# A change to a kernel

A Trainium2 kernel in raw Bass. Each change is traced through the code before it is run; then its result is given, and at the end why.

## The inputs

From the reference program:

~~~python
kernel_name = 'mk_rec_standalone_d1_rec_r8_165e10'
~~~

The reference program's inputs, by name, type and shape:

~~~text
r_dense_x: float32 [2048, 13]
r_sparse_off: int32 [26, 2048]
L0_rec_sparse_idx: int32 [26, 2048]
L0_rec_emb_tables: float32 [26, 12500, 64]
L0_rec_W_bot0: float32 [13, 512]
L0_rec_b_bot0: float32 [512]
L0_rec_W_bot1: float32 [512, 256]
L0_rec_b_bot1: float32 [256]
L0_rec_W_bot2: float32 [256, 64]
L0_rec_b_bot2: float32 [64]
L0_rec_W_top0: float32 [415, 512]
L0_rec_b_top0: float32 [512]
L0_rec_W_top1: float32 [512, 256]
L0_rec_b_top1: float32 [256]
L0_rec_W_top2: float32 [256, 1]
L0_rec_b_top2: float32 [1]
~~~

## The kernel

This version passes the check below.

~~~python
from contextlib import ExitStack
import concourse.bass as bass
from concourse import mybir
F32 = mybir.dt.float32
BF16 = mybir.dt.bfloat16
F16 = mybir.dt.float16
I32 = mybir.dt.int32
ALU = mybir.AluOpType
ACT = mybir.ActivationFunctionType
AX = mybir.AxisListType
P = 128
T = 26
FEA = T + 1
ROWS = 12500
D = 64
B = 2048
NB = B // P
HALF = B // 2
STEPS = 2 * NB - 1
DENSE, H0, H1 = 13, 512, 256
Y0, Y1 = 512, 256
CH = 256
NCH = B // CH
HCH = CH // 2
QUAD = 4
NJ = (T + QUAD - 1) // QUAD
FPAD = 32
SUB = 4
UNITS = HCH // (SUB * QUAD)
GB = 2 * SUB * QUAD
BANK = 512
BEATS = 8
ROWS_LEFT = NB + NB // 2 - 1
LAG = NB - 2
def build(nc, off, idx, tables, xT, Wb0, bb0, Wb1, bb1, Wb2, bb2, Wt0, bt0, Wt1, bt1, Wt2, bt2, out):
    with ExitStack() as ctx:
        def sb(name, shape, dt=F32):
            return ctx.enter_context(nc.sbuf_tensor(name, shape, dt))
        def sem(name):
            return ctx.enter_context(nc.semaphore(name))
        featT = sb("featT", [P, FEA * HALF])
        wt0 = sb("wt0", [P, NJ, Y0])
        z = sb("z", [P, 2, NJ, 2, HCH])
        x_sb = sb("x_sb", [DENSE, B])
        staged = sb("staged", [P, 2, GB, FPAD])
        NR = NB * D
        loop = sb("loop", [P, 2 * NR + 16 * P + NR])
        ge_lo = sb("ge_lo", [P, NB, P], BF16)
        eq_hi = sb("eq_hi", [P, NB, NB], BF16)
        lt_hi = sb("lt_hi", [P, NB, NB], BF16)
        lo_all = sb("lo_all", [P, (T + 1) * NB], F16)
        hi_all = sb("hi_all", [P, (T + 1) * NB], F16)
        lo_slot = sb("lo_slot", [P, NB])
        idx_all = sb("idx_all", [P, (T + 2) * NB], I32)
        idx_slot = sb("idx_slot", [P, 2, NB], I32)
        seg = sb("seg", [P, 2, NB])
        k_row = sb("k_row", [1, T * 32], I32)
        ident = sb("ident", [P, P])
        iota_l = sb("iota_l", [P, P], BF16)
        ones = sb("ones", [P, P], BF16)
        zeros = sb("zeros", [P, P], BF16)
        iota_h = sb("iota_h", [P, NB])
        bag_base = sb("bag_base", [P, NB])
        wt2 = sb("wt2", [P, Y1 // P])
        bias = sb("bias", [P, 16])
        cb0, cb1, cb2, ct0, ct1, ct2 = 0, 4, 6, 7, 11, 13
        def parts(tile, *widths):
            at, found = 0, []
            for w in widths:
                found.append(tile[:, at:at + w])
                at += w
            return found
        rows, member, pooled = parts(loop, 2 * NR, 16 * P, NR)
        rows = rows.rearrange("p (a r) -> p a r", a=2)
        member = member.rearrange("p (s b) -> p s b", b=P)
        top0, top1, wt1, y_out = parts(loop, Y0 // P * CH, Y1 // P * CH, Y0 // P * Y1, 2 * CH)
        top0 = top0.rearrange("p (m c) -> p m c", c=CH)
        top1 = top1.rearrange("p (m c) -> p m c", c=CH)
        wt1 = wt1.rearrange("p (k n) -> p k n", n=Y1)
        early = z[:, :, :, :, :].rearrange("p s n h b -> p (s n h b)")
        wb0, wb1, wb2, hid0, hid1 = parts(early, H0, H0 // P * H1, H1 // P * D, H0 // P * CH, H1 // P * CH)
        wb1 = wb1.rearrange("p (k n) -> p k n", n=H1)
        wb2 = wb2.rearrange("p (k n) -> p k n", n=D)
        hid0 = hid0.rearrange("p (m c) -> p m c", c=CH)
        hid1 = hid1.rearrange("p (m c) -> p m c", c=CH)
        wb0 = wb0[0:DENSE, :]
        late = featT[:, (FEA - 8) * HALF:]
        TN = T * NB
        PW = STEPS + LAG
        (thr_raw, thr_i, lo_i, hi_i, idx_raw, idx_base, passed, block_end, k_of_step, k_int, off0, thr) = parts(
            late, B, TN, TN, TN, TN, TN, (NB - 1) * PW, NB, 32, 32, 1, B + 1)
        thr_raw, thr_i, lo_i, hi_i, idx_raw, idx_base, k_int = (
            x.bitcast(I32) for x in (thr_raw, thr_i, lo_i, hi_i, idx_raw, idx_base, k_int))
        thr_raw, passed, k_of_step, k_int, off0, thr = (x[0:T, :] for x in (thr_raw, passed, k_of_step, k_int, off0, thr))
        ps = ctx.enter_context(nc.psum_tensor("ps", [P, 8 * BANK], F32))
        def bank(n, k=1):
            return ps[:, n * BANK:(n + k) * BANK]
        COUNTS = bank(3)[:, 0:NB]
        ACC = (0, 4)
        off_in, idx_in, w_in, x_in = sem("off_in"), sem("idx_in"), sem("w_in"), sem("x_in")
        top_in = sem("top_in")
        consts_ready = sem("consts_ready")
        pool_step = sem("pool_step")
        dve_step = sem("dve_step")
        idx_ready = sem("idx_ready")
        thr_ready = sem("thr_ready")
        thr_turned = sem("thr_turned")
        digit_ready = sem("digit_ready")
        hot_ready = sem("hot_ready")
        counts_ready = sem("counts_ready")
        seg_ready = sem("seg_ready")
        kint_ready = sem("kint_ready")
        krow_in = sem("krow_in")
        slot_ready = sem("slot_ready")
        rows_in = [[sem(f"rows_in_{par}{h}") for h in "ab"] for par in ("even_", "odd_")]
        member_ready = sem("member_ready")
        member_used = sem("member_used")
        acc_read = sem("acc_read")
        turned = sem("turned")
        turned_read = sem("turned_read")
        mlp_made = sem("mlp_made")
        mlp_read = sem("mlp_read")
        pads_ready = sem("pads_ready")
        staged_ready = sem("staged_ready")
        gram_made = sem("gram_made")
        gram_act = sem("gram_act")
        gram_dve = sem("gram_dve")
        x_placed = sem("x_placed")
        top_made = sem("top_made")
        top_read = sem("top_read")
        out_done = [sem("out_done_a"), sem("out_done_b")]
        pool_held, dve_held, pe_held = sem("pool_held"), sem("dve_held"), sem("pe_held")
        block = ctx.enter_context(nc.Block())
        def stair_registers(engine_type, t):
            _, ks = nc.values_load_multi_w_load_instructions(
                k_row[0:1, bass.ds(t * 32, STEPS)], engines=(engine_type,), min_val=0, max_val=NB - 1,
                skip_runtime_bounds_check_because="k is a count of at most 15 blocks")
            return [nc.s_assert_within(k, max(0, s - NB + 1), min(NB - 1, s),
                                       skip_runtime_bounds_check_because="the staircase stays within the blocks")
                    for s, k in enumerate(ks)]
        def beat_steps(u):
            return range(4 * u, min(4 * u + 4, STEPS))
        def copy_unit(eng, copy, cs, done, unit):
            eng.wait_ge(gram_made, unit + 5)
            slot, par, col = (unit // UNITS) % 2, unit % 2, unit % UNITS * SUB * QUAD
            for c in cs:
                for m in range(QUAD):
                    n = len(range(1 + m, FEA, QUAD))
                    first = c * T + m
                    src = ps[32 * c:32 * c + 32, (4 + 2 * par) * BANK:(6 + 2 * par) * BANK].rearrange(
                        "p (h g j) -> p h g j", h=2, g=SUB)[:, :, :, first:first + (n - 1) * QUAD + 1:QUAD]
                    dst = z[32 * m:32 * m + 32, slot, 0:n, :, col + c:col + SUB * QUAD:QUAD]
                    last = copy(dst.rearrange("p n h g -> p h g n"), src)
            last.then_inc(done, 1)
        def stage_batch(batch):
            nc.vector.wait_ge(gram_made, 2 * batch + 2)
            by_bag = featT[:, :].rearrange("p (f b) -> p f b", f=FEA)
            nc.vector.tensor_copy(staged[:, batch % 2, :, 0:FEA],
                                  by_bag[:, :, batch * GB:(batch + 1) * GB].rearrange("p f b -> p b f")
                                  ).then_inc(staged_ready, 1)
        def gram_unit(unit):
            pe = nc.tensor
            if unit % 2 == 0:
                pe.wait_ge(staged_ready, unit // 2 + 1)
            pe.wait_ge(gram_act, unit + 1)
            pe.wait_ge(gram_dve, unit + 1)
            for g in range(SUB):
                for half in range(2):
                    b0 = SUB * QUAD * (unit % 2) + QUAD * g
                    four = staged[D * half:D * half + D, unit // 2 % 2, b0:b0 + QUAD, :]
                    at = (4 + 2 * (unit % 2) + half) * BANK + g * P
                    last = pe.matmul(ps[:, at:at + QUAD * T], four.rearrange("p b f -> p (b f)"),
                                     four[:, :, 1:FEA], start=True, stop=True)
            last.then_inc(gram_made, 1)
        MLP_TILES = (0, 1, 2, 3), (4, 5, 6)
        @block.sync
        def _(sp):
            sp.dma_start(idx_raw, idx).then_inc(idx_in, 16)
            sp.dma_start(thr_raw, off).then_inc(off_in, 16)
            sp.dma_start(x_sb[:, :], xT).then_inc(x_in, 16)
            sp.dma_start(wb0, Wb0).then_inc(x_in, 16)
            sp.dma_start(wb1, Wb1.rearrange("(k p) n -> p k n", p=P)).then_inc(x_in, 16)
            sp.dma_start(wb2, Wb2.rearrange("(k p) n -> p k n", p=P)).then_inc(x_in, 16)
            for col, vec, n, w in ((cb0, bb0, H0, P), (cb1, bb1, H1, P), (cb2, bb2, D, D),
                                   (ct0, bt0, Y0, P), (ct1, bt1, Y1, P), (ct2, bt2, 1, 1)):
                sp.dma_start(bias[0:w, col:col + n // w], vec).then_inc(w_in, 16)
            sp.dma_start(wt2[:, :], Wt2).then_inc(w_in, 16)
            sp.dma_start(wt0[:, :, :], Wt0).then_inc(w_in, 16)
            sp.wait_ge(kint_ready, 1)
            sp.dma_start(k_row[0:1, :].rearrange("a (t s) -> a t s", t=T), k_int).then_inc(krow_in, 16)
            sp.wait_ge(turned_read, T + 2)
            sp.dma_start(wt1, Wt1.rearrange("(k p) n -> p k n", p=P)).then_inc(top_in, 16)
            answer = out.rearrange("a (h c b) -> a c h b", h=2, c=NCH)
            for c in range(NCH):
                sp.wait_ge(top_read, 7 * (c + 1))
                sp.dma_start(answer[:, c], y_out[0:1, (c % 2) * CH:(c % 2 + 1) * CH].rearrange(
                    "a (h b) -> a h b", h=2)).then_inc(out_done[c % 2], 16)
            sp.wait_ge(out_done[0], 16 * NCH // 2)
            sp.wait_ge(out_done[1], 16 * NCH // 2)
        W_IN = 8 * 16
        @block.gpsimd
        def _(pool):
            g = nc.gpsimd
            small = dict(channel_multiplier=0, allow_small_or_imprecise_dtypes=True)
            g.iota(idx_base, [[ROWS, T], [0, NB]], base=0, channel_multiplier=0).then_inc(consts_ready, 1)
            g.memset(ident[:, :], 0.0).then_inc(pool_step, 1)
            pool.wait_ge(pool_step, 1)
            g.affine_select(out=ident[:, :], in_=ident[:, :], compare_op=ALU.not_equal, fill=1.0, base=0,
                            pattern=[[-1, P]], channel_multiplier=1).then_inc(consts_ready, 1)
            g.iota(block_end, [[P, NB]], base=P, **small).then_inc(consts_ready, 1)
            g.iota(iota_l[:, :], [[1, P]], base=0, **small).then_inc(consts_ready, 1)
            g.iota(iota_h[:, :], [[1, NB]], base=0, **small).then_inc(consts_ready, 1)
            g.iota(bag_base[:, :], [[P, NB]], base=0, **small).then_inc(consts_ready, 1)
            g.memset(ones[:, :], 1.0).then_inc(consts_ready, 1)
            g.memset(zeros[:, :], 0.0).then_inc(consts_ready, 1)
            g.memset(staged[:, :, :, :], 0.0).then_inc(pads_ready, 1)
            table_rows = tables.rearrange("t r d -> (t r) d")
            with pool.Fori(0, T // 2) as it:
                for par in range(2):
                    for h in range(2):
                        pool.wait_ge(slot_ready, 4 * it + 2 * par + h + 1)
                        pool.sem_inc(pool_held, 1)
                        for k in range(h * NB // 2, (h + 1) * NB // 2):
                            g.indirect_dma_start(
                                rows[:, par, k * D:(k + 1) * D], None, table_rows,
                                bass.IndirectOffsetOnAxis(ap=idx_slot[:, par, k:k + 1], axis=0),
                            ).then_inc(rows_in[par][h], 16)
        CONSTS = 8
        @block.vector
        def _(dve):
            v = nc.vector
            chain = [0]
            def link(ins):
                chain[0] += 1
                ins.then_inc(dve_step, 1)
                dve.wait_ge(dve_step, chain[0])
            dve.wait_ge(idx_in, 16)
            dve.wait_ge(consts_ready, 1)
            v.memset(idx_all[:, TN:], 0)
            v.tensor_tensor(idx_all[:, 0:TN], idx_raw, idx_base, ALU.add).then_inc(idx_ready, 1)
            v.memset(pooled, 0.0).then_inc(acc_read, 1)
            dve.wait_ge(off_in, 16)
            v.memset(lo_all[:, TN:], 0.0)
            v.memset(hi_all[:, TN:], 0.0)
            v.memset(thr[:, 0:1], 0.0)
            v.memset(thr[:, B:B + 1], float(B))
            v.tensor_copy(off0, thr_raw[:, 0:1])
            link(v.tensor_copy(thr[:, 1:B], thr_raw[:, 1:B]))
            s = B // 2
            while s:
                n = B // (2 * s)
                mid = thr[:, s:s + (n - 1) * 2 * s + 1:2 * s]
                left = thr[:, 0:(n - 1) * 2 * s + 1:2 * s]
                right = thr[:, 2 * s:2 * s + (n - 1) * 2 * s + 1:2 * s]
                link(v.tensor_tensor(mid, mid, left, ALU.max))
                link(v.tensor_tensor(mid, mid, right, ALU.min))
                s //= 2
            link(v.tensor_scalar(off0, off0, 0.0, None, ALU.max))
            v.tensor_tensor(thr[:, 0:1], off0, thr[:, 1:2], ALU.min).then_inc(thr_ready, 1)
            dve.wait_ge(consts_ready, CONSTS)
            table = passed.rearrange("p (k j) -> p k j", k=NB - 1)
            v.memset(table[:, :, 0:LAG + 1], 0.0)
            v.memset(table[:, :, LAG + NB:], 1.0)
            starts = thr[:, P:B:P].rearrange("p (k j) -> p k j", k=1).broadcast_to([T, NB - 1, NB - 1])
            ends = block_end[0:T, 0:NB - 1].rearrange("p (k j) -> p k j", j=1).broadcast_to([T, NB - 1, NB - 1])
            link(v.tensor_tensor(table[:, :, LAG + 1:LAG + NB], starts, ends, ALU.is_ge))
            diagonal = passed[:, LAG:LAG + (NB - 1) * (PW - 1)].rearrange("p (k s) -> p s k", k=NB - 1)
            v.memset(k_int, 0)
            link(v.tensor_reduce(k_of_step[:, 0:STEPS], diagonal[:, 0:STEPS, :], AX.X, ALU.add))
            v.tensor_copy(k_int[:, 0:STEPS], k_of_step[:, 0:STEPS]).then_inc(kint_ready, 1)
            dve.wait_ge(thr_turned, 1)
            link(v.tensor_copy(thr_i.rearrange("p (t c) -> p c t", t=T),
                               bank(0)[:, 0:TN].rearrange("p (c t) -> p c t", t=T)))
            link(v.tensor_scalar(lo_i, thr_i, P - 1, None, ALU.bitwise_and))
            link(v.tensor_scalar(hi_i, thr_i, 7, None, ALU.arith_shift_right))
            link(v.tensor_copy(lo_all[:, 0:TN], lo_i))
            link(v.tensor_copy(hi_all[:, 0:TN], hi_i))
            def digits(t):
                hi = hi_all[:, bass.ds(t * NB, NB)].rearrange("p (c h) -> p c h", h=1).broadcast_to([P, NB, NB])
                io = iota_h[:, :].rearrange("p (c h) -> p c h", c=1).broadcast_to([P, NB, NB])
                v.tensor_tensor(eq_hi[:, :, :], hi, io, ALU.is_equal)
                v.tensor_tensor(lt_hi[:, :, :], hi, io, ALU.is_lt)
                v.tensor_copy(lo_slot[:, :], lo_all[:, bass.ds(t * NB, NB)]).then_inc(digit_ready, 1)
                dve.wait_ge(digit_ready, t + 1)
                dve.sem_inc(dve_held, 1)
            def low_digit(c):
                return v.tensor_scalar(ge_lo[:, c, :], iota_l[:, :], lo_slot[:, c:c + 1], None, ALU.is_ge)
            def find_seg(par, t):
                dve.wait_ge(counts_ready, t + 1)
                v.tensor_scalar(seg[:, par, :], COUNTS, -1.0, None, ALU.add).then_inc(seg_ready, 1)
            digits(0)
            for c in range(NB):
                last = low_digit(c)
            last.then_inc(hot_ready, 1)
            find_seg(0, 0)
            def table_sums(par, t):
                ks = stair_registers(mybir.EngineType.DVE, t)
                dve.wait_ge(seg_ready, t + 1)
                dve.sem_inc(dve_held, 1)
                for u in range(BEATS):
                    s1 = beat_steps(u)[-1]
                    seen = STEPS * t + STEPS + (s1 - 16) + 1 if s1 >= 16 else STEPS * t + min(s1 + 16, STEPS - 1) + 1
                    dve.wait_ge(member_used, seen)
                    dve.sem_inc(dve_held, 1)
                    for s in beat_steps(u):
                        last = v.tensor_scalar(member[:, s % 16, :], iota_l[:, :], bag_base[:, bass.ds(ks[s] * -1 + s, 1)],
                                               seg[:, par, bass.ds(ks[s], 1)], ALU.add, ALU.is_equal)
                    last.then_inc(member_ready, 1)
                    if u == 0:
                        digits(t + 1)
                    for c in (2 * u, 2 * u + 1):
                        last = low_digit(c)
                    if u == BEATS - 1:
                        last.then_inc(hot_ready, 1)
                find_seg(1 - par, t + 1)
            dve.wait_ge(krow_in, 16)
            with dve.Fori(0, T // 2) as it:
                for par in range(2):
                    table_sums(par, 2 * it + par)
            dve.wait_ge(pads_ready, 1)
            dve.wait_ge(turned_read, T + 2)
            stage_batch(0)
            for unit in range(NCH * UNITS):
                if unit % 2 == 0 and unit + 2 < NCH * UNITS:
                    stage_batch(unit // 2 + 1)
                if unit % UNITS == 0 and unit >= 2 * UNITS:
                    dve.wait_ge(top_made, 7 * (unit // UNITS - 2) + 4)
                copy_unit(dve, v.tensor_copy, (3,), gram_dve, unit)
        @block.scalar
        def _(act):
            a = nc.scalar
            def hand_indices(par, t, h):
                w = NB // 2
                a.copy(idx_slot[:, par, h * w:(h + 1) * w],
                       idx_all[:, bass.ds(t * NB + h * w, w)]).then_inc(slot_ready, 1)
            def mlp_tile(c, half, i):
                act.wait_ge(mlp_made, 7 * c + 7 * NCH // 2 * half + i + 1)
                src = bank(6 + i % 2)[:, 0:CH]
                if i < 4:
                    a.activation(hid0[:, i, :], src, ACT.Relu, bias=bias[:, cb0 + i:cb0 + i + 1]).then_inc(mlp_read, 1)
                elif i < 6:
                    a.activation(hid1[:, i - 4, :], src, ACT.Relu,
                                 bias=bias[:, cb1 + i - 4:cb1 + i - 3]).then_inc(mlp_read, 1)
                else:
                    a.activation(featT[D * half:D * half + D, bass.ds(c * CH, CH)], src[0:D, :],
                                 ACT.Relu, bias=bias[0:D, cb2:cb2 + 1]).then_inc(mlp_read, 1)
            def copy_turned(par, t):
                act.wait_ge(turned, t + 1)
                a.copy(featT[:, bass.ds(t * HALF, HALF)], bank(ACC[par], 2)).then_inc(turned_read, 1)
            def table(par, t, tile=None):
                tiles = MLP_TILES[par] if tile else ()
                for i in tiles[:1]:
                    tile(i)
                copy_turned(1 - par, t)
                for i in tiles[1:3]:
                    tile(i)
                act.wait_ge(member_used, t * STEPS + STEPS + ROWS_LEFT)
                hand_indices(par, t + 2, 0)
                for i in tiles[3:]:
                    tile(i)
                act.wait_ge(member_used, t * STEPS + 2 * STEPS)
                hand_indices(par, t + 2, 1)
                a.copy(pooled.rearrange("p (j h d) -> p h j d", h=2, d=D),
                       bank(ACC[par], 2).rearrange("p (h j d) -> p h j d", h=2, d=D)).then_inc(acc_read, 1)
            act.wait_ge(idx_ready, 1)
            for par in range(2):
                for h in range(2):
                    hand_indices(par, par, h)
            act.wait_ge(w_in, W_IN)
            act.wait_ge(thr_turned, 1)
            for half in range(2):
                with act.Fori(0, NCH // 2) as c:
                    for par in range(2):
                        table(par, NCH * half + 2 * c + par, lambda i: mlp_tile(c, half, i))
            with act.Fori(NCH, T // 2) as it:
                for par in range(2):
                    table(par, 2 * it + par)
            copy_turned(1, T)
            def top_tile(c, i):
                act.wait_ge(top_made, 7 * c + i + 1)
                if i < 4:
                    a.activation(top0[:, i, :], bank(i)[:, 0:CH], ACT.Relu,
                                 bias=bias[:, ct0 + i:ct0 + i + 1]).then_inc(top_read, 1)
                elif i < 6:
                    a.activation(top1[:, i - 4, :], bank(i - 4)[:, 0:CH], ACT.Relu,
                                 bias=bias[:, ct1 + i - 4:ct1 + i - 3]).then_inc(top_read, 1)
                else:
                    if c >= 2:
                        act.wait_ge(out_done[c % 2], 16 * (c // 2))
                    a.activation(y_out[0:1, (c % 2) * CH:(c % 2 + 1) * CH], bank(2)[0:1, 0:CH], ACT.Sigmoid,
                                 bias=bias[0:1, ct2:ct2 + 1]).then_inc(top_read, 1)
            for c in range(NCH):
                if c >= 2:
                    act.wait_ge(top_made, 7 * (c - 2) + 4)
                for half in range(2):
                    last = a.copy(z[D:P, c % 2, NJ - 1, half, :],
                                  featT[D * half:D * half + D, c * HCH:(c + 1) * HCH])
                last.then_inc(x_placed, 1)
                for u in range(UNITS):
                    copy_unit(act, a.copy, (0, 1, 2), gram_act, UNITS * c + u)
                    if c and u:
                        top_tile(c - 1, u - 1)
            for i in range(7):
                top_tile(NCH - 1, i)
        @block.tensor
        def _(pe):
            mm = nc.tensor.matmul
            pe.sem_inc(member_used, STEPS)
            pe.sem_inc(turned_read, 1)
            pe.sem_inc(mlp_read, 1)
            pe.sem_inc(gram_made, 4)
            pe.sem_inc(gram_act, 2)
            pe.sem_inc(gram_dve, 2)
            pe.wait_ge(consts_ready, CONSTS)
            pe.wait_ge(thr_ready, 1)
            for c in range(NB):
                last = nc.tensor.transpose(bank(0)[:, c * T:(c + 1) * T], thr[:, c * P:(c + 1) * P], ident[0:T, 0:T])
            last.then_inc(thr_turned, 1)
            def count(t):
                pe.wait_ge(hot_ready, t + 1)
                for c in range(NB):
                    mm(COUNTS, ones[:, :], lt_hi[:, c, :], start=(c == 0), stop=False)
                for c in range(NB):
                    last = mm(COUNTS, ge_lo[:, c, :], eq_hi[:, c, :], start=False, stop=(c == NB - 1))
                last.then_inc(counts_ready, 1)
            count(0)
            def top_tile(c, i):
                zc = z[:, c % 2].rearrange("p n h b -> p n (h b)")
                if i == 0:
                    pe.wait_ge(x_placed, c + 1)
                    pe.wait_ge(gram_act, UNITS * (c + 1) + 2)
                    pe.wait_ge(gram_dve, UNITS * (c + 1) + 2)
                    if c == 0:
                        pe.wait_ge(top_in, 16)
                if i < 4:
                    if c:
                        pe.wait_ge(top_read, 7 * (c - 1) + (5, 6, 7, 4)[i])
                    dst = bank(i)[:, 0:CH]
                    pairs = [(wt0[:, n, i * P:(i + 1) * P], zc[:, n]) for n in range(NJ)]
                else:
                    pe.wait_ge(top_read, 7 * c + (4, 4, 6)[i - 4])
                    if i < 6:
                        dst = bank(i - 4)[:, 0:CH]
                        pairs = [(wt1[:, k, (i - 4) * P:(i - 3) * P], top0[:, k, :]) for k in range(Y0 // P)]
                    else:
                        dst = bank(2)[0:1, 0:CH]
                        pairs = [(wt2[:, k:k + 1], top1[:, k, :]) for k in range(Y1 // P)]
                for k, (weights, moving) in enumerate(pairs):
                    last = mm(dst, weights, moving, start=(k == 0), stop=(k == len(pairs) - 1))
                last.then_inc(top_made, 1)
            def mlp_tile(c, half, i):
                n7 = 7 * c + 7 * NCH // 2 * half
                pe.wait_ge(mlp_read, n7 + (1, 1, 2, 3, 5, 5, 7)[i])
                if i < 4:
                    pe.sem_inc(pe_held, 1)
                dst = bank(6 + i % 2)[:, 0:CH]
                if i < 4:
                    mm(dst, wb0[:, i * P:(i + 1) * P], x_sb[:, bass.ds(half * HALF + c * CH, CH)],
                       start=True, stop=True).then_inc(mlp_made, 1)
                elif i < 6:
                    for k in range(H0 // P):
                        last = mm(dst, wb1[:, k, (i - 4) * P:(i - 3) * P], hid0[:, k, :],
                                  start=(k == 0), stop=(k == H0 // P - 1))
                    last.then_inc(mlp_made, 1)
                else:
                    for k in range(H1 // P):
                        last = mm(dst[0:D, :], wb2[:, k, :], hid1[:, k, :], start=(k == 0), stop=(k == H1 // P - 1))
                    last.then_inc(mlp_made, 1)
            def turn(par, t):
                pe.wait_ge(acc_read, t + 1)
                for j in range(NB // 2):
                    last = nc.tensor.transpose(bank(ACC[par], 2)[:, j * P:(j + 1) * P],
                                               pooled[:, j * P:(j + 1) * P], ident[:, :])
                last.then_inc(turned, 1)
            def table(par, it, t, tile=None):
                ks = stair_registers(mybir.EngineType.PE, t)
                acc = ACC[par]
                pe.wait_ge(turned_read, t + 1)
                for h in range(2):
                    mm(bank(acc + h)[:, 0:D], zeros[:, :], zeros[:, 0:D], start=True, stop=False, skip_group_check=True)
                pe.wait_ge(rows_in[par][0], 128 * it + 128)
                for u in range(BEATS):
                    if u == 2:
                        turn(1 - par, t)
                        pe.wait_ge(rows_in[par][1], 128 * it + 128)
                    pe.wait_ge(member_ready, t * BEATS + u + 1)
                    for s in beat_steps(u):
                        mm(ps[:, bass.ds(ks[s] * -D + (s * D + acc * BANK), D)], member[:, s % 16, :],
                           rows[:, par, bass.ds(ks[s] * D, D)], start=False, stop=(s == STEPS - 1),
                           skip_group_check=True).then_inc(member_used, 1)
                    if tile and u % 2 == 0 and u // 2 < len(MLP_TILES[par]):
                        tile(MLP_TILES[par][u // 2])
                count(t + 1)
            pe.wait_ge(krow_in, 16)
            pe.wait_ge(x_in, 64)
            pe.wait_ge(w_in, W_IN)
            for half in range(2):
                with pe.Fori(0, NCH // 2) as c:
                    for par in range(2):
                        table(par, NCH // 2 * half + c, NCH * half + 2 * c + par, lambda i: mlp_tile(c, half, i))
            with pe.Fori(NCH, T // 2) as it:
                for par in range(2):
                    table(par, it, 2 * it + par)
            turn(1, T)
            for c in range(NCH):
                for u in range(UNITS):
                    gram_unit(UNITS * c + u)
                    if c and u:
                        top_tile(c - 1, u - 1)
            for i in range(7):
                top_tile(NCH - 1, i)
_INS = ["off", "idx", "tables", "xT", "Wb0", "bb0", "Wb1", "bb1", "Wb2", "bb2", "Wt0", "bt0", "Wt1", "bt1", "Wt2", "bt2"]
def kernel(r_dense_x, r_sparse_off, L0_rec_sparse_idx, L0_rec_emb_tables, L0_rec_W_bot0, L0_rec_b_bot0,
           L0_rec_W_bot1, L0_rec_b_bot1, L0_rec_W_bot2, L0_rec_b_bot2, L0_rec_W_top0, L0_rec_b_top0,
           L0_rec_W_top1, L0_rec_b_top1, L0_rec_W_top2, L0_rec_b_top2):
    import numpy as np
    import concourse.bacc as bacc
    from concourse.bass_utils import run_bass_kernel_spmd as run
    def column(vec, w):
        return np.ascontiguousarray(np.asarray(vec).reshape(-1, w).T)
    w0 = np.asarray(L0_rec_W_top0)
    wt0 = np.zeros((P, NJ, Y0), w0.dtype)
    row = D
    for i in range(FEA):
        for j in range(i + 1, FEA):
            wt0[32 * ((j - 1) % QUAD) + i, (j - 1) // QUAD] = w0[row]
            row += 1
    wt0[D:P, NJ - 1] = w0[0:D]
    data = {
        "off": np.asarray(r_sparse_off),
        "idx": np.ascontiguousarray(np.asarray(L0_rec_sparse_idx).reshape(T, NB, P).transpose(2, 0, 1).reshape(P, T * NB)),
        "tables": np.asarray(L0_rec_emb_tables),
        "xT": np.ascontiguousarray(np.asarray(r_dense_x).T),
        "Wb0": np.asarray(L0_rec_W_bot0), "bb0": column(L0_rec_b_bot0, P),
        "Wb1": np.asarray(L0_rec_W_bot1), "bb1": column(L0_rec_b_bot1, P),
        "Wb2": np.asarray(L0_rec_W_bot2), "bb2": column(L0_rec_b_bot2, D),
        "Wt0": wt0, "bt0": column(L0_rec_b_top0, P),
        "Wt1": np.asarray(L0_rec_W_top1), "bt1": column(L0_rec_b_top1, P),
        "Wt2": column(L0_rec_W_top2, P), "bt2": column(L0_rec_b_top2, 1),
    }
    nc = bacc.Bacc("TRN2", target_bir_lowering=False, num_devices=1)
    args = [nc.dram_tensor(n, data[n].shape, mybir.dt.from_np(data[n].dtype), kind="ExternalInput").ap() for n in _INS]
    out = nc.dram_tensor("out", (1, B), F32, kind="ExternalOutput").ap()
    build(nc, *args, out)
    result = run(nc, [data], core_ids=[0])
    return result.results[0]["out"].reshape(B)
~~~

## The check

Each version is built for the chip and then run in the instruction-level simulator with its race detector on. The run must end, and the outputs must be finite and agree with the reference within bounds. A version can fail by a data race, a semaphore race, a deadlock, NaN or inf, wrong values, a read of memory that it has not written, or a refusal by the build. The simulator fills memory that was never written with NaN and refuses most reads of bytes that still belong to an earlier tile.

## Change 1, to the kernel above

~~~diff
--- before.py
+++ after.py
@@ -42,7 +42,8 @@
         wt0 = sb("wt0", [P, NJ, Y0])
         z = sb("z", [P, 2, NJ, 2, HCH])
         x_sb = sb("x_sb", [DENSE, B])
-        staged = sb("staged", [P, 2, GB, FPAD])
+        still = sb("still", [P, 2, GB, FPAD])
+        moving = sb("moving", [P, 2, GB // QUAD, 2, QUAD, T])
         NR = NB * D
         loop = sb("loop", [P, 2 * NR + 16 * P + NR])
         ge_lo = sb("ge_lo", [P, NB, P], BF16)
@@ -120,8 +121,8 @@
         turned_read = sem("turned_read")
         mlp_made = sem("mlp_made")
         mlp_read = sem("mlp_read")
-        pads_ready = sem("pads_ready")
-        staged_ready = sem("staged_ready")
+        staged_dve = sem("staged_dve")
+        staged_act = sem("staged_act")
         gram_made = sem("gram_made")
         gram_act = sem("gram_act")
         gram_dve = sem("gram_dve")
@@ -148,30 +149,33 @@
                     n = len(range(1 + m, FEA, QUAD))
                     first = c * T + m
                     src = ps[32 * c:32 * c + 32, (4 + 2 * par) * BANK:(6 + 2 * par) * BANK].rearrange(
-                        "p (h g j) -> p h g j", h=2, g=SUB)[:, :, :, first:first + (n - 1) * QUAD + 1:QUAD]
+                        "p (g h j) -> p h g j", h=2, g=SUB)[:, :, :, first:first + (n - 1) * QUAD + 1:QUAD]
                     dst = z[32 * m:32 * m + 32, slot, 0:n, :, col + c:col + SUB * QUAD:QUAD]
                     last = copy(dst.rearrange("p n h g -> p h g n"), src)
             last.then_inc(done, 1)
-        def stage_batch(batch):
-            nc.vector.wait_ge(gram_made, 2 * batch + 2)
-            by_bag = featT[:, :].rearrange("p (f b) -> p f b", f=FEA)
-            nc.vector.tensor_copy(staged[:, batch % 2, :, 0:FEA],
-                                  by_bag[:, :, batch * GB:(batch + 1) * GB].rearrange("p f b -> p b f")
-                                  ).then_inc(staged_ready, 1)
+        def features(first, half=None):
+            rows_of = slice(0, P) if half is None else slice(D * half, D * half + D)
+            return featT[rows_of, first * HALF:].rearrange("p (f b) -> p b f", b=HALF)
+        def stage_moving(copy, batch, half):
+            bags = features(1, half)[:, batch * GB:(batch + 1) * GB]
+            return copy(moving[D * half:D * half + D, batch % 2, :, half],
+                        bags.rearrange("p (g b) f -> p g b f", b=QUAD))
         def gram_unit(unit):
             pe = nc.tensor
             if unit % 2 == 0:
-                pe.wait_ge(staged_ready, unit // 2 + 1)
+                pe.wait_ge(staged_dve, unit // 2 + 1)
+                pe.wait_ge(staged_act, unit // 2 + 1)
             pe.wait_ge(gram_act, unit + 1)
             pe.wait_ge(gram_dve, unit + 1)
+            slot = unit // 2 % 2
             for g in range(SUB):
-                for half in range(2):
-                    b0 = SUB * QUAD * (unit % 2) + QUAD * g
-                    four = staged[D * half:D * half + D, unit // 2 % 2, b0:b0 + QUAD, :]
-                    at = (4 + 2 * (unit % 2) + half) * BANK + g * P
-                    last = pe.matmul(ps[:, at:at + QUAD * T], four.rearrange("p b f -> p (b f)"),
-                                     four[:, :, 1:FEA], start=True, stop=True)
+                group = SUB * (unit % 2) + g
+                at = (4 + 2 * (unit % 2)) * BANK + 2 * P * g
+                last = pe.matmul(ps[:, at:at + 2 * P].rearrange("p (h j) -> p h j", h=2)[:, :, 0:QUAD * T],
+                                 still[:, slot, QUAD * group:QUAD * (group + 1)].rearrange("p b f -> p (b f)"),
+                                 moving[:, slot, group].rearrange("p h b f -> p h (b f)"), start=True, stop=True)
             last.then_inc(gram_made, 1)
+        MLP_FROM = T // 2 - NCH
         MLP_TILES = (0, 1, 2, 3), (4, 5, 6)
         @block.sync
         def _(sp):
@@ -213,7 +217,6 @@
             g.iota(bag_base[:, :], [[P, NB]], base=0, **small).then_inc(consts_ready, 1)
             g.memset(ones[:, :], 1.0).then_inc(consts_ready, 1)
             g.memset(zeros[:, :], 0.0).then_inc(consts_ready, 1)
-            g.memset(staged[:, :, :, :], 0.0).then_inc(pads_ready, 1)
             table_rows = tables.rearrange("t r d -> (t r) d")
             with pool.Fori(0, T // 2) as it:
                 for par in range(2):
@@ -234,6 +237,9 @@
                 chain[0] += 1
                 ins.then_inc(dve_step, 1)
                 dve.wait_ge(dve_step, chain[0])
+            v.memset(still[:, :, :, FEA:], 0.0)
+            v.memset(moving[0:D, :, :, 1], 0.0)
+            v.memset(moving[D:P, :, :, 0], 0.0)
             dve.wait_ge(idx_in, 16)
             dve.wait_ge(consts_ready, 1)
             v.memset(idx_all[:, TN:], 0)
@@ -317,12 +323,15 @@
             with dve.Fori(0, T // 2) as it:
                 for par in range(2):
                     table_sums(par, 2 * it + par)
-            dve.wait_ge(pads_ready, 1)
+            def stage(batch):
+                dve.wait_ge(gram_made, 2 * batch + 2)
+                v.tensor_copy(still[:, batch % 2, :, 0:FEA], features(0)[:, batch * GB:(batch + 1) * GB])
+                stage_moving(v.tensor_copy, batch, 0).then_inc(staged_dve, 1)
             dve.wait_ge(turned_read, T + 2)
-            stage_batch(0)
+            stage(0)
             for unit in range(NCH * UNITS):
                 if unit % 2 == 0 and unit + 2 < NCH * UNITS:
-                    stage_batch(unit // 2 + 1)
+                    stage(unit // 2 + 1)
                 if unit % UNITS == 0 and unit >= 2 * UNITS:
                     dve.wait_ge(top_made, 7 * (unit // UNITS - 2) + 4)
                 copy_unit(dve, v.tensor_copy, (3,), gram_dve, unit)
@@ -368,13 +377,13 @@
                     hand_indices(par, par, h)
             act.wait_ge(w_in, W_IN)
             act.wait_ge(thr_turned, 1)
+            with act.Fori(0, MLP_FROM) as it:
+                for par in range(2):
+                    table(par, 2 * it + par)
             for half in range(2):
                 with act.Fori(0, NCH // 2) as c:
                     for par in range(2):
-                        table(par, NCH * half + 2 * c + par, lambda i: mlp_tile(c, half, i))
-            with act.Fori(NCH, T // 2) as it:
-                for par in range(2):
-                    table(par, 2 * it + par)
+                        table(par, 2 * c + (2 * MLP_FROM + NCH * half + par), lambda i: mlp_tile(c, half, i))
             copy_turned(1, T)
             def top_tile(c, i):
                 act.wait_ge(top_made, 7 * c + i + 1)
@@ -389,6 +398,11 @@
                         act.wait_ge(out_done[c % 2], 16 * (c // 2))
                     a.activation(y_out[0:1, (c % 2) * CH:(c % 2 + 1) * CH], bank(2)[0:1, 0:CH], ACT.Sigmoid,
                                  bias=bias[0:1, ct2:ct2 + 1]).then_inc(top_read, 1)
+            def stage(batch):
+                act.wait_ge(gram_made, 2 * batch + 2)
+                stage_moving(a.copy, batch, 1).then_inc(staged_act, 1)
+            act.wait_ge(turned_read, T + 2)
+            stage(0)
             for c in range(NCH):
                 if c >= 2:
                     act.wait_ge(top_made, 7 * (c - 2) + 4)
@@ -397,7 +411,10 @@
                                   featT[D * half:D * half + D, c * HCH:(c + 1) * HCH])
                 last.then_inc(x_placed, 1)
                 for u in range(UNITS):
-                    copy_unit(act, a.copy, (0, 1, 2), gram_act, UNITS * c + u)
+                    unit = UNITS * c + u
+                    if unit % 2 == 0 and unit + 2 < NCH * UNITS:
+                        stage(unit // 2 + 1)
+                    copy_unit(act, a.copy, (0, 1, 2), gram_act, unit)
                     if c and u:
                         top_tile(c - 1, u - 1)
             for i in range(7):
@@ -494,13 +511,14 @@
             pe.wait_ge(krow_in, 16)
             pe.wait_ge(x_in, 64)
             pe.wait_ge(w_in, W_IN)
+            with pe.Fori(0, MLP_FROM) as it:
+                for par in range(2):
+                    table(par, it, 2 * it + par)
             for half in range(2):
+                it0 = MLP_FROM + NCH // 2 * half
                 with pe.Fori(0, NCH // 2) as c:
                     for par in range(2):
-                        table(par, NCH // 2 * half + c, NCH * half + 2 * c + par, lambda i: mlp_tile(c, half, i))
-            with pe.Fori(NCH, T // 2) as it:
-                for par in range(2):
-                    table(par, it, 2 * it + par)
+                        table(par, c + it0, 2 * c + (2 * it0 + par), lambda i: mlp_tile(c, half, i))
             turn(1, T)
             for c in range(NCH):
                 for u in range(UNITS):
~~~

### Trace

1. The diff in order.
 - `staged` [P,2,32,32] becomes `still` (same shape) and `moving` [P,2,8,2,4,26].
 - `pads_ready` and `staged_ready` become `staged_dve` and `staged_act`.
 - `copy_unit` reads PSUM as `(g h j)`, not `(h g j)`.
 - `stage_batch` is replaced by `features` and `stage_moving`, and `gram_unit` issues one matmul per g over 128 partitions.
 - `MLP_FROM` = 13-8 = 5 is added.
 - The Pool memset of the pads goes, and DVE gains three memsets.
 - DVE's staging writes `still` and the lower half of `moving`. ACT gains staging of the upper half, with a `turned_read` wait.
 - On ACT and PE the MLP loops move behind the plain loops.

2. Space. Unchanged tensors: `featT` 110592, `wt0` 14336, `z` 14336, `x_sb` 8192, `loop` 20480, `ge_lo` 4096, `eq_hi`+`lt_hi` 1024, `lo_all`+`hi_all` 1728, `idx_all` 1792, `k_row` 3328, and the small ones 1800 (`ident` 512, three bf16 [P,P] 768, and 520 for the rest). With `still` 8192 and `moving` 3328×4 = 13312 the sum is 203208 bytes. The Trainium skill (SBUF) gives about 208 KiB usable, 212992, so about 9.6 KiB remains.

3. Gram geometry. For unit 0, g=0: `at` = 4×512 = 2048, and the output is columns 0–103 and 128–231 of bank 4. g=1 starts at 2304, g=2 at 2560 (bank 5), g=3 at 2816, ending at 3047. For odd units `at` starts at 3072, in banks 6 and 7. No output crosses a bank, and N = 208. `start=True` clears only has_written bits in the bank, and each group is a single matmul, so earlier columns keep their data. Stationary is 4×32 = 128 columns on K = 128. Output row is 32b'+f', column 128h+26b+f. `copy_unit` with h=2, g=4, j=128 reads offset 256g+128h+26c+m+4n, which is where the matmul wrote. For c=3, m=3, n=5: 78+3+20 = 101, below 104. The layout closes.

4. Does K = 128 mix the two halves of bags? Column block h takes `moving[:, slot, group]` at h. For h=0, partitions 64–127 are zero by `v.memset(moving[D:P, :, :, 0], 0.0)`; for h=1, partitions 0–63 by `v.memset(moving[0:D, :, :, 1], 0.0)`. Stationary rows of the other half multiply zeros and are finite. Each block is therefore its own half's product.

5. Who writes all those bytes? `still` columns 0–26 come from DVE `stage`, 27–31 from the DVE memset on both slots. `moving[0:D,..,0]` comes from DVE, `moving[D:P,..,1]` from ACT. PE waits `staged_dve` and `staged_act`, each ≥ unit//2+1. The memsets precede `staged_dve` on DVE, whose queue the skill calls strict FIFO. The removed `pads_ready` wait guarded only the removed Pool memset. Nothing unwritten is read.

6. Operand shapes. `features(1, half)` is featT from 1024 on, 26×1024, as [64,1024,26]; a batch gives [64,32,26], split to [64,8,4,26], matching the destination. `features(0)` gives [128,32,27] into `still[:, slot, :, 0:27]`. Three free dims at most; the memset of `moving` has four, two pairs of them contiguous. Starts at partition 0 or 64 match between source and destination. The last batch is 31: bags 992–1023. ACT and DVE both may access SBUF. This closes.

7. Slot reuse. Batch b waits `gram_made` ≥ 2b+2. `gram_made` starts at 4, and batch b-2 holds units 2b-4 and 2b-3, whose completion brings it to 4+(2b-2) = 2b+2. Batch 2 waits 6 (units 0, 1), and batch 31 waits 64 (through unit 59). Exact on both engines.

8. Can ACT's new waits form a cycle? ACT: `stage(0)` (4 ≥ 2), x copy, `stage(1)` (4 ≥ 4), copy 0 (needs 5), copy 1 (6), `stage(2)` (6), copy 2 (7). PE unit 2 needs staging 2 and `gram_act` 3, which copy 0 gives. Middle: unit 10, ACT `stage(6)` waits 14, through unit 9, already issued. PE has `top_tile(0,0)` between units 9 and 10, needing `gram_act` 10, the copies of units 0–7; ACT has done those. PE unit 10 needs `staged_act` 6, given at unit 8. Last: unit 60 stages batch 31, and units 62 and 63 stage nothing. PE unit 62 needs staging 32, which is then met. No cycle.

9. Loop bounds. Plain loops: t = 0..9. First MLP table: 2·0+10 = 10; half 1, c=3, par 1: 6+18+1 = 25. PE `it` = c+5 or c+9, ending at 12, so `rows_in` waits 128·12+128 = 1664 = 13×8×16. Both engines agree, and DVE and Pool loops are untouched. MLP counts depend on c and half only.

10. Feature 0. Table 0's `copy_turned` writes zeros there, and ACT's MLP tile 6 now overwrites from table 11 on, up to table 25. Does DVE read before the last one lands? That activation precedes `copy_turned(1, T)` on ACT, whose increment brings `turned_read` to 1+27 = T+2. ACT's x copy now also follows that wait. FIFO order closes it.

11. Late MLP against `z`, which holds `wb0`..`hid1`. The last PE read is tile 6 of table 25. PE then issues `turn(1, T)`, whose `turned` gates `copy_turned(1, T)`; the skill states matmuls complete in program order. ACT writes z only afterwards, and DVE after `gram_made` 5. The `hid1` writes were awaited by tile 6 (`mlp_read` n7+7). Ordered.

12. Banks 6 and 7. MLP's last read is bank 6, by ACT, before its `staged_act` increment. Unit 1 writes banks 6 and 7 after staging. Banks 4 and 5 are read by `copy_turned(1, T)`, ahead of `turned_read` T+2 and so of both stagings. During the gram, DVE reads quadrant 3 and ACT quadrants 0–2 of the same banks, which the skill allows, while PE writes the other pair because of `gram_act` and `gram_dve` ≥ unit+1. No collision.

13. Weighing. Nothing found fails. The riskiest new access is the late MLP's last write to feature 0 and its weights in `z`; the wait on `turned` in `copy_turned(1, T)`, behind `turn(1, T)`, and DVE's own wait on `turned_read` T+2 close it. Residual doubt lies with the builder's acceptance of the two-run matmul output and the four-dim memset. The forecast is a pass.

Verdict before the run: it passes the check (chance of passing: 88 in 100).

### Result

The version passed the check.

## Why change 1 passed

A near version failed with a data race:

~~~text
RaceCondition: Single-core race (core 0)
READ(featT) without proper synchronization with prior op WRITE(featT) which is Activation instruction #165, but this READ is only synchronized with Activation instructions through #164.
Prior Instruction I-2177 : ACT TensorCopy wait:S[turned]>=27 out=[dt.float32@featT_set+26624:[[27648, 128], [1, 1024]]] in=[dt.float32@ps_set+2048:[[4096, 128], [1, 1024]]]  update:S[turned_read]++1
Current Instruction I-2179 : ACT TensorCopy wait:S[gram_made]>=2 out=[dt.float32@moving_set+213096:[[3328, 64], [208, 8], [1, 104]]] in=[dt.float32@featT_set+1770496:[[27648, 64], [1, 32], [1024, 26]]]  update:S[staged_act]++1
~~~

From that version to this one:

~~~diff
--- before.py
+++ after.py
@@ -402,4 +402,5 @@
                 act.wait_ge(gram_made, 2 * batch + 2)
                 stage_moving(a.copy, batch, 1).then_inc(staged_act, 1)
+            act.wait_ge(turned_read, T + 2)
             stage(0)
             for c in range(NCH):
~~~

The easiest place to break is ACT reading `featT` straight after writing it. `copy_turned(1, T)` writes feature 26 (offset 26624 = 26 × 1024), and ACT's new `stage(0)` reads features 1 to 26 of partitions 64 to 127. The copy's increment is the 27th on top of PE's initial 1, so `turned_read` reaches 28 = T + 2. `act.wait_ge(turned_read, T + 2)` therefore holds ACT until that write has completed.

The near version differs only by that line. Its message pairs I-2177, the `copy_turned` write updating `turned_read`, with I-2179, the staging read that waits only for `gram_made` ≥ 2. PE raises `gram_made` by 4 at its start, so that wait is met early and orders nothing against ACT's own write. The read was synchronised "through #164" while the writer is #165.

The rule, from the message, is that queue order on one engine does not order a read after a write; a completion wait does. The Bass notes agree ("Same-engine waits: Often required"). In the kernel before the change, DVE did all staging behind its own `dve.wait_ge(turned_read, T + 2)`. The near version on a chip: not run.

The trace in hindsight. The forecast was right. The deciding line was reached in step 12, which puts `copy_turned(1, T)` "ahead of turned_read T+2 and so of both stagings", but for PSUM banks 4 and 5. Step 10 applies the wait to feature 0 and ACT's x copy. No step follows ACT's `stage(0)` reading feature 26, the pair in the near version's message, so the wait was credited without its sharpest use. The result settles step 13's doubt about the builder: the two-run matmul output and the four-dim memset were accepted. Behaviour on a chip: not run.

To carry over. When work that reads a buffer is moved or split onto the engine that last wrote it, check for a wait or an explicit drain that covers that write's completion, because queue order alone does not order the read.
